# Mode mixing with the modes as stationary operand, a transpose back, and the kernel and spread stages re-pipelined over new PSUM banks

A Trainium2 kernel in raw Bass, reviewed for correctness before it was run.

## The reference

~~~python
import numpy as np
import jax
import jax.numpy as jnp
def _softmax(x, axis=-1):
    return jax.nn.softmax(x, axis=axis)
def _gelu(x):
    return jax.nn.gelu(x, approximate=True)
def _silu(x):
    return jax.nn.silu(x)
def _sigmoid(x):
    return jax.nn.sigmoid(x)
def _layernorm(x, axis=-1, eps=1e-5):
    m = jnp.mean(x, axis=axis, keepdims=True)
    v = jnp.var(x, axis=axis, keepdims=True)
    return (x - m) / jnp.sqrt(v + eps)
def _scatter_add(tgt, idx, src, axis=0):
    return tgt.at[idx].add(src)
def _segment_sum(src, seg, n):
    return jax.ops.segment_sum(src, seg, n)
kernel_name = 'mk_conv_seq_d1_conv_nhwc64_cd6556'
def setup_inputs(seed: int = 0):
    np.random.seed(seed)
    _w = jnp.asarray
    def _rec_inputs():
        import jax
        import jax.numpy as jnp
        _gk = jax.random.key(seed)
        x = -7.109e-05 + 0.9999 * jax.random.normal(jax.random.fold_in(_gk, 1), (16, 256, 256, 64), jnp.float32)
        return x
    x = _rec_inputs()
    def _L0_conv_setup():
        import jax, jax.numpy as jnp
        import numpy as np
        B, H, W, C = (16, 256, 256, 64)
        M1, M2 = (20, 20)
        key = jax.random.key(seed)
        k1, k2, k3, k4 = jax.random.split(key, 4)
        std = 5.0 / 3.0 * np.sqrt(2.0 / (C + C))
        points = jax.random.normal(k1, (B, H, W, C), dtype=jnp.float32)
        kernel_real = std * jax.random.normal(k2, (M1, M2, C, C), dtype=jnp.float32)
        kernel_imag = std * jax.random.normal(k3, (M1, M2, C, C), dtype=jnp.float32)
        w_lin = jax.random.normal(k4, (C, C), dtype=jnp.float32) / np.sqrt(C)
        return {'points': points, 'kernel_real': kernel_real, 'kernel_imag': kernel_imag, 'w_lin': w_lin}
    _L0_conv_all = _L0_conv_setup()
    _L0_conv_in = {k: v for k, v in _L0_conv_all.items() if k in ('kernel_real', 'kernel_imag', 'w_lin', )}
    del _L0_conv_all
    return {
        "x": x,
        "L0_conv_kernel_real": _L0_conv_in["kernel_real"],
        "L0_conv_kernel_imag": _L0_conv_in["kernel_imag"],
        "L0_conv_w_lin": _L0_conv_in["w_lin"],
    }
def reference(x, L0_conv_kernel_real, L0_conv_kernel_imag, L0_conv_w_lin):
    import jax
    import jax.numpy as jnp
    def _L0_conv_ref(points, kernel_real, kernel_imag, w_lin):
        import jax, jax.numpy as jnp
        import numpy as np
        B, H, W, C = (16, 256, 256, 64)
        M1, M2 = (20, 20)
        kernel = kernel_real + 1j * kernel_imag
        fft = jnp.fft.rfftn(points, axes=(1, 2))
        idx1 = jnp.concatenate([jnp.arange(H - M1 // 2, H), jnp.arange(0, M1 // 2)])
        modes = fft[:, idx1, :M2, :]
        modes = jnp.einsum('xyij,bxyj->bxyi', kernel, modes)
        Wr = W // 2 + 1
        spec = jnp.zeros((B, H, Wr, C), dtype=fft.dtype)
        spec = spec.at[:, idx1, :M2, :].set(modes)
        ifft = jnp.fft.irfftn(spec, s=(H, W), axes=(1, 2))
        return ifft + points @ w_lin.T + points
    def _gn(v, G=32, eps=1e-5):
        B_, H_, W_, C_ = v.shape
        g = v.reshape(B_, H_, W_, G, C_ // G)
        m = jnp.mean(g, axis=(1, 2, 4), keepdims=True)
        s = jnp.var(g, axis=(1, 2, 4), keepdims=True)
        return ((g - m) / jnp.sqrt(s + eps)).reshape(v.shape)
    def _ln_c(v, eps=1e-6):
        m = jnp.mean(v, axis=-1, keepdims=True)
        s = jnp.var(v, axis=-1, keepdims=True)
        return (v - m) / jnp.sqrt(s + eps)
    def _ln_t(v, eps=1e-5):
        m = jnp.mean(v, axis=-1, keepdims=True)
        s = jnp.var(v, axis=-1, keepdims=True)
        return (v - m) / jnp.sqrt(s + eps)
    def _to_tokens(v):
        B_, H_, W_, C_ = v.shape
        return v.reshape(B_, H_ * W_, C_)
    def _from_tokens(t, like):
        return t.reshape(like.shape)
    x = _L0_conv_ref(x, L0_conv_kernel_real, L0_conv_kernel_imag, L0_conv_w_lin)
    return x
_drawn_inputs = setup_inputs
def setup_inputs(seed=0):
    import zlib
    import numpy as np
    out = dict(_drawn_inputs(seed))
    spreads = {}
    factors = {}
    for name, (base, spread) in spreads.items():
        noise = np.random.default_rng([zlib.crc32(name.encode()), seed]).standard_normal(out[name].shape)
        drawn = base * np.exp(spread * noise) if base else spread * noise
        out[name] = jnp.asarray(drawn.astype(out[name].dtype))
    for name, factor in factors.items():
        out[name] = (out[name] * factor).astype(out[name].dtype)
    return out
~~~

## The kernel before

This version passed the check below.

~~~python
from contextlib import ExitStack
import concourse.bass as bass
from concourse import mybir
F32 = mybir.dt.float32
BF16 = mybir.dt.bfloat16
ALU = mybir.AluOpType
P = 128
H = W = 256
C = 64
KX = 20
KP = 11
ROWS = 2 * KP - 1
MODES_Y = 20
TILE_W = 32
TILE = TILE_W * C
SLOTS = 8
TILES = 2 * W // TILE_W
UNIT = 512
UNITS = TILES * TILE // UNIT
GROUPS = 16
BROWS = 6 * ROWS
SROWS = 3 * 2 * KX
YCOLS = 4 * 2 * KX
def wait(eng, sem, value):
    if not (isinstance(value, int) and value <= 0):
        eng.wait_ge(sem, value)
def sub(base, offset, dims):
    return bass.AP(base.tensor, base.offset + offset, [list(base.ap[0])] + dims)
def spectral_conv(nc, x, k_re, k_im, w_lin, t_h, t_w, t_id, t_sel, t_iw, t_ih, t_part, out):
    NB = x.shape[0]
    BH = NB // 2
    RB = NB * YCOLS
    SB = 2 * C * ROWS
    with ExitStack() as ctx:
        def sb(name, shape, dt):
            return ctx.enter_context(nc.sbuf_tensor(name, shape, dt))
        def sem(name):
            return ctx.enter_context(nc.semaphore(name))
        bank = [ctx.enter_context(nc.psum_tensor(f"bank{i}", [P, UNIT], F32)) for i in range(8)]
        dft_h = sb("dft_h", [P, 2, 32], F32)
        dft_w = sb("dft_w", [P, 2, 4, 2 * KX], F32)
        ident = sb("ident", [P, P], F32)
        sel = sb("sel", [P, C], BF16)
        inv_w = sb("inv_w", [SROWS, 2, W], BF16)
        inv_h = sb("inv_h", [BROWS, 2, P], BF16)
        part = sb("part", [BROWS, 2], F32)
        zero = sb("zero", [P, C], F32)
        w_nat = sb("w_nat", [P, P], F32)
        w_blk = sb("w_blk", [P, P], F32)
        ring = sb("ring", [P, SLOTS * TILE], F32)
        KN = MODES_Y * C * C // P
        kbuf = [ring[:, q * 3 * KN:(q + 1) * 3 * KN] for q in range(2)]
        at = 6 * KN
        lbuf = [ring[:, at + q * 4 * KN:at + (q + 1) * 4 * KN] for q in range(2)]
        at += 8 * KN
        ypart = ring[:, at:at + RB].bitcast(BF16)
        at += RB
        ysum = ring[:, at:at + 2 * KX * NB]
        at += 2 * KX * NB
        yrest = ring[:, at:at + 2 * KX * NB]
        at += 2 * KX * NB
        yminus = ring[:, at:at + KX * NB]
        assert at + KX * NB <= SLOTS * TILE
        half_buf = sb("half_buf", [P, 2 * P * C], BF16)
        bst = [half_buf[0:BROWS, h * P * C:(h + 1) * P * C] for h in range(2)]
        modes = half_buf[:, 0:2 * 2 * KP * KX * NB].bitcast(F32)
        spec = sb("spec", [P, max(16, NB) * SB], BF16)
        hrow = spec[:, 0:2 * 16 * W].bitcast(F32)
        hcol = spec[:, 2 * 16 * W:2 * 16 * W + 4 * ROWS * C].bitcast(F32)
        xt = sb("xt", [P, 2, UNIT], F32)
        copies = sb("copies", [SROWS, 2, 8 * BROWS], BF16)
        b1 = sb("b1", [BROWS, 2, UNIT], BF16)
        brest = sb("brest", [BROWS, 2, UNIT], F32)
        b2 = sb("b2", [BROWS, 2, UNIT], BF16)
        tables_in = sem("tables_in")
        cast_in = sem("cast_in")
        w_zeroed = sem("w_zeroed")
        w_turned = sem("w_turned")
        w_ready = sem("w_ready")
        x_in = [sem(f"x_in{s}") for s in range(SLOTS)]
        h_done = sem("h_done")
        h_evac = sem("h_evac")
        turn_done = sem("turn_done")
        turn_act = sem("turn_act")
        turn_dve = sem("turn_dve")
        w_done = sem("w_done")
        modes_in = sem("modes_in")
        k_in = [sem(f"k_in{q}") for q in range(2)]
        k_neg = sem("k_neg")
        kt_group = sem("kt_group")
        kt_act = sem("kt_act")
        kt_dve = sem("kt_dve")
        mix_done = sem("mix_done")
        yminus_in = sem("yminus_in")
        ysum_in = sem("ysum_in")
        y1_in = sem("y1_in")
        yrest_in = sem("yrest_in")
        y2_in = sem("y2_in")
        y3_in = sem("y3_in")
        zeroed = sem("zeroed")
        s_done = sem("s_done")
        s_act = sem("s_act")
        s_dve = sem("s_dve")
        xt_done = sem("xt_done")
        xt_in = sem("xt_in")
        unit_done = sem("unit_done")
        added = sem("added")
        stored = [sem(f"stored{s}") for s in range(SLOTS)]
        copies_in = sem("copies_in")
        iw_done = sem("iw_done")
        b1_in = sem("b1_in")
        brest_in = sem("brest_in")
        b2_in = sem("b2_in")
        b_in = sem("b_in")
        def slot(s):
            return ring[:, s * TILE:(s + 1) * TILE]
        def x_tile(t, b, j):
            hh, wq = j % 2, j // 2
            return t[bass.ds(b, 1), hh * P:(hh + 1) * P, wq * TILE_W:(wq + 1) * TILE_W, :].rearrange(
                "b h w c -> h (b w c)")
        block = ctx.enter_context(nc.Block())
        @block.sync
        def _(sp):
            def load(b, j):
                sp.dma_start(slot(j % SLOTS), x_tile(x, b, j)).then_inc(x_in[j % SLOTS], 16)
            for dst, src in ((dft_h, t_h), (ident, t_id)):
                sp.dma_start(dst[:], src).then_inc(tables_in, 16)
            for j in range(SLOTS):
                load(0, j)
            for dst, src in ((dft_w, t_w), (part, t_part)):
                sp.dma_start(dst[:], src).then_inc(tables_in, 16)
            sp.wait_ge(w_zeroed, 1)
            for e in range(2):
                sp.dma_start(w_nat[e * C:(e + 1) * C, e * C:(e + 1) * C], w_lin).then_inc(tables_in, 16)
            def forward(b, last):
                for t in range(TILES // 2):
                    later = t + SLOTS // 2
                    if last and later >= TILES // 2:
                        break
                    sp.wait_ge(h_done, b * (TILES // 2) + t + 1)
                    for hh in range(2):
                        if later < TILES // 2:
                            load(b, 2 * later + hh)
                        else:
                            load(b + 1, 2 * (later - TILES // 2) + hh)
            with sp.Fori(0, NB - 1) as b:
                forward(b, False)
            forward(NB - 1, True)
            def kernels(q, row, order):
                for t, src in enumerate((k_im, k_re)):
                    flat = src[bass.ds(row, 1)].rearrange("x y i j -> (x y i) j").rearrange("(s p) j -> p s j", p=P)
                    dst = kbuf[q].rearrange("p (s t j) -> p s t j", t=3, j=C)[:, :, t, :]
                    sp.dma_start(dst, flat).then_inc(k_in[q], 16)
            sp.wait_ge(h_done, NB * (TILES // 2))
            kernels(0, 10, 0)
            kernels(1, 11, 1)
            sp.wait_ge(kt_group, 6)
            kernels(0, 9, 2)
            with sp.Fori(2, 10) as k:
                minus_k = sp.snap(k * -1 + 10)
                sp.wait_ge(kt_group, 6 * (2 * k - 2))
                kernels(1, 10 + k, 2 * k - 1)
                sp.wait_ge(kt_group, 6 * (2 * k - 1))
                kernels(0, minus_k, 2 * k)
            sp.wait_ge(kt_group, 6 * 18)
            kernels(1, 0, 19)
            sp.wait_ge(s_done, 8 * 10 + 4)
            for j in range(SLOTS):
                load(0, j)
            def inverse(b, first, last):
                for j in range(TILES):
                    sp.wait_ge(added, b * UNITS + 4 * (j + 1))
                    sp.dma_start(x_tile(out, b, j), slot(j % SLOTS)).then_inc(stored[j % SLOTS], 16)
                    if (first and j == 0) or (last and j + SLOTS - 1 >= TILES):
                        continue
                    before = (j - 1) % SLOTS
                    n = 2 * b + (j - 1) // SLOTS + 1
                    sp.wait_ge(stored[before], 16 * n)
                    j2 = j + SLOTS - 1
                    load(b if j2 < TILES else b + 1, j2 % TILES)
            inverse(0, True, False)
            with sp.Fori(1, NB - 1) as b:
                inverse(b, False, False)
            inverse(NB - 1, False, True)
            for s in range(SLOTS):
                sp.wait_ge(stored[s], 16 * 2 * NB)
        @block.gpsimd
        def _(pool):
            pool.memset(w_nat[:], 0.0).then_inc(w_zeroed, 1)
            for dst, src in ((sel, t_sel), (inv_w, t_iw), (inv_h, t_ih)):
                pool.dma_start(dst[:], src).then_inc(cast_in, 16)
            pool.wait_ge(h_done, NB * (TILES // 2))
            pool.memset(ypart, 0.0).then_inc(zeroed, 1)
            pool.memset(zero[:], 0.0).then_inc(zeroed, 1)
            pool.wait_ge(zeroed, 2)
            def negate(q, count):
                pool.wait_ge(k_in[q], 32 * count)
                of = kbuf[q].rearrange("p (s t j) -> p s t j", t=3, j=C)
                pool.tensor_tensor(of[:, :, 2, :], sub(zero[:], 0, [[0, 10], [1, C]]), of[:, :, 0, :],
                                   ALU.subtract).then_inc(k_neg, 1)
            negate(0, 1)
            negate(1, 1)
            negate(0, 2)
            with pool.Fori(2, 10) as k:
                negate(1, k)
                negate(0, k + 1)
            negate(1, 10)
        @block.tensor
        def _(pe):
            pe.wait_ge(tables_in, 6 * 16)
            pe.wait_ge(cast_in, 3 * 16)
            pe.transpose(bank[7][:, 0:P], w_nat[:], ident[:]).then_inc(w_turned, 1)
            def forward(b):
                for t in range(TILES // 2):
                    for hh in range(2):
                        s = 2 * (t % (SLOTS // 2)) + hh
                        pe.wait_ge(x_in[s], 16 * (2 * b + t // (SLOTS // 2) + 1))
                    if t > 1:
                        pe.wait_ge(h_evac, b * (TILES // 2) + t - 1)
                    for hh in range(2):
                        tile = slot(2 * (t % (SLOTS // 2)) + hh).rearrange("p (w c) -> p w c", c=C)
                        for g in range(4):
                            last = pe.matmul(bank[t % 2][32 * g:32 * g + 32, :], dft_h[:, hh, :],
                                             tile[:, :, 16 * g:16 * g + 16], start=hh == 0, stop=hh == 1,
                                             tile_position=(0, 32 * g))
                    last.then_inc(h_done, 1)
                pe.wait_ge(h_evac, (b + 1) * (TILES // 2))
                for j in range(8):
                    if j >= 4:
                        pe.wait_ge(turn_act if j % 2 else turn_dve, 4 * b + (j - 4) // 2 + 1)
                    wh = j // 4
                    for q in range(4):
                        c16 = 4 * (j % 4) + q
                        last = pe.transpose(bank[2 + j % 4][:, P * q:P * (q + 1)],
                                            hrow[:, c16 * W + wh * P:c16 * W + (wh + 1) * P], ident[:])
                    last.then_inc(turn_done, 1)
                pe.wait_ge(turn_act, 4 * (b + 1))
                pe.wait_ge(turn_dve, 4 * (b + 1))
                for k in range(KP):
                    rows = [(0, k)] + [(1, KP - 1 + k)] * (k > 0)
                    todo = [(wh, sc, m) for wh in range(2) for sc, m in rows]
                    for n, (wh, sc, m) in enumerate(todo):
                        for ri in range(2):
                            last = pe.matmul(bank[6][ri * C:(ri + 1) * C, 2 * KX * k:2 * KX * (k + 1)],
                                             hcol[:, (wh * ROWS + m) * C:(wh * ROWS + m + 1) * C],
                                             dft_w[:, wh, 2 * sc + ri, :],
                                             start=n == 0, stop=n == len(todo) - 1, tile_position=(0, ri * C))
                last.then_inc(w_done, 1)
                pe.wait_ge(modes_in, b + 1)
            with pe.Fori(0, NB) as b:
                forward(b)
            def turn_kernels(q, first=False):
                q, buf = q
                pe.wait_ge(k_neg, q + 1)
                for t in range(2):
                    for j in range(3):
                        if t == 0 and not first:
                            pe.wait_ge(kt_dve, 3 * q - 2 + j)
                        if t == 1:
                            pe.wait_ge(kt_act, 3 * q + j + 1)
                        for s in range(4 * j, min(4 * j + 4, 10)):
                            last = pe.transpose(bank[j][:, P * (s - 4 * j):P * (s - 4 * j + 1)],
                                                kbuf[buf][:, (3 * s + 1 - t) * C:(3 * s + 3 - t) * C], ident[:])
                        last.then_inc(kt_group, 1)
            def mix(q, k, minus):
                q, buf = q
                pe.wait_ge(kt_act, 3 * q + 3)
                pe.wait_ge(kt_dve, 3 * q + 3)
                if minus:
                    wait(pe, yminus_in, k - 1)
                else:
                    wait(pe, ysum_in, k)
                for kx in range(KX):
                    at = ((minus * KP + k) * KX + kx) * NB
                    last = pe.matmul(bank[3 + minus][:, kx * NB:(kx + 1) * NB],
                                     lbuf[buf][:, kx * P:(kx + 1) * P],
                                     modes[:, bass.ds(at, NB)], start=True, stop=True)
                last.then_inc(mix_done, 1)
            def spread(k):
                pe.wait_ge(y3_in, k + 1)
                pe.wait_ge(y1_in, k + 1)
                zero = isinstance(k, int) and k == 0
                for i in range(4 if zero else 8):
                    row, ps, bh = i // 4, i // 2 % 2, i % 2
                    wait(pe, s_dve if bh else s_act, i // 2 if zero else 4 * k - 2 + i // 2)
                    for b in range(BH):
                        o = row * RB + (bh * BH + b) * YCOLS + ps * 2 * KX
                        last = pe.matmul(bank[5 + bh][0:SROWS, b * C:(b + 1) * C], ypart[:, o:o + SROWS],
                                         sel[:], start=True, stop=True)
                    last.then_inc(s_done, 1)
            def step(k):
                turn_kernels((2 * k, 0))
                mix((2 * k - 1, 1), k, 0)
                spread(k - 1)
                turn_kernels((2 * k + 1, 1))
                mix((2 * k, 0), k, 1)
            turn_kernels((0, 0), first=True)
            turn_kernels((1, 1))
            mix((0, 0), 0, 0)
            step(1)
            with pe.Fori(2, 10) as k:
                step(k)
            mix((19, 1), 10, 1)
            spread(9)
            spread(10)
            def turn_x(U, u):
                if u % 4 == 0:
                    j = u // 4
                    n, s = U
                    pe.wait_ge(x_in[j % SLOTS], 16 * (2 * NB + 2 * n + j // SLOTS + 1))
                n, s = U
                wait(pe, xt_in, n * UNITS + u - 1)
                base = (u // 4) % SLOTS * TILE + (u % 4) * UNIT
                for q in range(4):
                    last = pe.transpose(bank[u % 2][:, P * q:P * (q + 1)],
                                        ring[:, base + P * q:base + P * (q + 1)], ident[:])
                last.then_inc(xt_done, 1)
            def inverse_w(b, half, v):
                n = (2 * b + half) * GROUPS + v
                wait(pe, brest_in, n - 1)
                pe.wait_ge(copies_in, n + 1)
                for c in range(4):
                    for ps in range(2):
                        at = (2 * c + ps) * BROWS
                        last = pe.matmul(bank[6 + v % 2][0:BROWS, c * P:(c + 1) * P],
                                         copies[:, v % 2, at:at + BROWS],
                                         inv_w[:, ps, half * P:(half + 1) * P], start=ps == 0, stop=ps == 1)
                last.then_inc(iw_done, 1)
            def sum_unit(b, u):
                j = u // 4
                hh, wq, half = j % 2, j // 2, j // 8
                if u % (UNITS // 2) == 0:
                    pe.wait_ge(b_in, (2 * b + half + 1) * GROUPS)
                wait(pe, added, b * UNITS + u - 3)
                at = (wq % 4 * TILE_W * C) + (u % 4) * UNIT
                o = bank[2 + u % 4]
                pe.matmul(o[:], inv_h[:, hh, :], bst[half][:, at:at + UNIT], start=True, stop=False)
                pe.wait_ge(xt_in, b * UNITS + u + 1)
                for q in range(4):
                    last = pe.matmul(o[:, P * q:P * (q + 1)], xt[:, u % 2, P * q:P * (q + 1)], w_blk[:],
                                     start=False, stop=q == 3)
                last.then_inc(unit_done, 1)
            def inverse(b, last):
                for u in range(UNITS):
                    if u + 1 < UNITS:
                        turn_x((b, 0), u + 1)
                    elif not last:
                        turn_x((b + 1, 0), 0)
                    if u % 2 == 0:
                        v = u // 2 % GROUPS
                        if u < UNITS // 2:
                            inverse_w(b, 1, v)
                        elif not last:
                            inverse_w(b + 1, 0, v)
                    sum_unit(b, u)
            for v in range(GROUPS):
                inverse_w(0, 0, v)
            turn_x((0, 0), 0)
            inverse(0, False)
            with pe.Fori(1, NB - 1) as b:
                inverse(b, False)
            inverse(NB - 1, True)
        def put_turned(copy, j):
            wh = j // 4
            src = bank[2 + j % 4][:].rearrange("p (q g m) -> p q g m", q=4, g=4)[:, :, :, 0:ROWS]
            return copy(sub(hcol, wh * ROWS * C + 4 * (j % 4), [[1, 4], [16, 4], [C, ROWS]]), src)
        def put_kernels(copy, t, j, buf):
            n = min(4, 10 - 4 * j)
            src = bank[j][:, 0:n * P].rearrange("p (s m i) -> p s m i", m=2, i=C)
            return copy(sub(lbuf[buf], 4 * j * 2 * P + t * C, [[2 * P, n], [P, 2], [1, C]]), src)
        def put_spread(copy, i, k):
            row, ps, bh = i // 4, i // 2 % 2, i % 2
            kyr = k + 10 * row
            src = bank[5 + bh][0:SROWS, 0:BH * C].rearrange("p (b c) -> p b c", c=C)
            return copy(sub(spec[0:SROWS, :], kyr + bh * BH * SB + ps * ROWS, [[SB, BH], [2 * ROWS, C]]), src)
        def halves(rows, rep):
            for ri in range(2):
                yield (slice(ri * C, (ri + 1) * C),
                       sub(ypart[ri * C:(ri + 1) * C, :], rep * 2 * KX + ri * KX,
                           [[RB + (1 - 2 * ri) * KX, rows], [YCOLS, NB], [1, KX]]))
        def by_image(buf, part_slice, rows):
            return sub(buf[part_slice, :], 0, [[KX * NB, rows], [1, NB], [NB, KX]])
        @block.scalar
        def _(act):
            act.wait_ge(w_turned, 1)
            act.copy(w_blk[:], bank[7][:, 0:P]).then_inc(w_ready, 1)
            def forward(b):
                for t in range(TILES // 2):
                    act.wait_ge(h_done, b * (TILES // 2) + t + 1)
                    act.copy(sub(hrow, t * TILE_W, [[1, TILE_W], [W, 16]]),
                             bank[t % 2][:].rearrange("p (w c) -> p w c", c=16)).then_inc(h_evac, 1)
                for j in range(1, 8, 2):
                    act.wait_ge(turn_done, 8 * b + j + 1)
                    put_turned(act.copy, j).then_inc(turn_act, 1)
                act.wait_ge(w_done, b + 1)
                src = bank[6][:, 0:KP * 2 * KX].rearrange("p (k s x) -> p k s x", s=2, x=KX)
                dst = modes.rearrange("p (s k x b) -> p k s x b", s=2, k=KP, b=NB)[:, :, :, :, bass.ds(b, 1)]
                for s in range(2):
                    last = act.copy(dst[:, :, s].rearrange("p k x b -> p k (x b)"), src[:, :, s])
                last.then_inc(modes_in, 1)
            with act.Fori(0, NB) as b:
                forward(b)
            def kernels(q, buf):
                wait(act, mix_done, q - 1)
                for j in range(3):
                    act.wait_ge(kt_group, 6 * q + j + 1)
                    put_kernels(act.copy, 0, j, buf).then_inc(kt_act, 1)
            def minus(k, mixed):
                act.wait_ge(mix_done, mixed)
                act.wait_ge(ysum_in, k)
                act.copy(yminus, bank[4][:, 0:KX * NB]).then_inc(yminus_in, 1)
            def parts(k, rows, s_before):
                act.wait_ge(ysum_in, k + 1)
                wait(act, s_done, s_before)
                for rep in (1, 3):
                    for ps, dst in halves(rows, rep):
                        last = act.copy(dst, by_image(ysum, ps, rows))
                last.then_inc(y1_in, 1)
                act.wait_ge(yrest_in, k + 1)
                for ps, dst in halves(rows, 2):
                    last = act.copy(dst, by_image(yrest, ps, rows))
                last.then_inc(y2_in, 1)
                for i in range(0, 4 * rows, 2):
                    act.wait_ge(s_done, s_before + i + 1)
                    put_spread(act.copy, i, k).then_inc(s_act, 1)
            act.wait_ge(zeroed, 1)
            kernels(0, 0)
            kernels(1, 1)
            kernels(2, 0)
            parts(0, 1, 0)
            kernels(3, 1)
            with act.Fori(2, 10) as k:
                minus(k - 1, 2 * k - 1)
                kernels(2 * k, 0)
                parts(k - 1, 2, 8 * k - 12)
                kernels(2 * k + 1, 1)
            minus(9, 19)
            parts(9, 2, 8 * 9 - 4)
            minus(10, 20)
            parts(10, 2, 8 * 10 - 4)
            def take_x(b, u):
                act.wait_ge(xt_done, b * UNITS + u + 1)
                wait(act, unit_done, b * UNITS + u - 1)
                act.copy(xt[:, u % 2, :], bank[u % 2][:]).then_inc(xt_in, 1)
            def first_part(b, half, v):
                n = (2 * b + half) * GROUPS + v
                act.wait_ge(iw_done, n + 1)
                wait(act, brest_in, n - 1)
                act.copy(b1[:, v % 2, :], bank[6 + v % 2][0:BROWS, :]).then_inc(b1_in, 1)
            def second_part(b, half, v):
                n = (2 * b + half) * GROUPS + v
                act.wait_ge(brest_in, n + 1)
                wait(act, b_in, n - 1)
                act.copy(b2[:, v % 2, :], brest[:, v % 2, :]).then_inc(b2_in, 1)
            def inverse(b, last):
                for u in range(UNITS):
                    if u + 1 < UNITS:
                        take_x(b, u + 1)
                    elif not last:
                        take_x(b + 1, 0)
                    v = u // 2 % GROUPS
                    step = second_part if u % 2 else first_part
                    if u < UNITS // 2:
                        step(b, 1, v)
                    elif not last:
                        step(b + 1, 0, v)
            first_part(0, 0, 0)
            for v in range(GROUPS):
                if v + 1 < GROUPS:
                    first_part(0, 0, v + 1)
                second_part(0, 0, v)
            take_x(0, 0)
            inverse(0, False)
            with act.Fori(1, NB - 1) as b:
                inverse(b, False)
            inverse(NB - 1, True)
        @block.vector
        def _(dve):
            def exact_copy(dst, src):
                return dve.tensor_scalar(dst, src, 1.0, None, ALU.mult)
            def forward(b):
                for j in range(0, 8, 2):
                    dve.wait_ge(turn_done, 8 * b + j + 1)
                    put_turned(dve.tensor_copy, j).then_inc(turn_dve, 1)
                dve.wait_ge(w_done, b + 1)
            with dve.Fori(0, NB) as b:
                forward(b)
            def kernels(q, buf):
                wait(dve, mix_done, q - 1)
                for j in range(3):
                    dve.wait_ge(kt_group, 6 * q + 3 + j + 1)
                    put_kernels(dve.tensor_copy, 1, j, buf).then_inc(kt_dve, 1)
            yk = bank[3][:, 0:KX * NB]
            row = [ysum[:, r * KX * NB:(r + 1) * KX * NB] for r in range(2)]
            def combine(k):
                if isinstance(k, int) and k == 0:
                    dve.wait_ge(mix_done, 1)
                    dve.tensor_copy(row[0], yk).then_inc(ysum_in, 1)
                elif isinstance(k, int) and k == 10:
                    dve.wait_ge(yminus_in, 10)
                    dve.tensor_copy(row[0], yminus)
                    dve.tensor_scalar(row[1][0:C, :], yminus[0:C, :], -1.0, None, ALU.mult)
                    dve.tensor_copy(row[1][C:P, :], yminus[C:P, :]).then_inc(ysum_in, 1)
                else:
                    dve.wait_ge(mix_done, 2 * k)
                    dve.wait_ge(yminus_in, k)
                    dve.tensor_tensor(row[0], yk, yminus, ALU.add)
                    dve.tensor_tensor(row[1][0:C, :], yk[0:C, :], yminus[0:C, :], ALU.subtract)
                    dve.tensor_tensor(row[1][C:P, :], yminus[C:P, :], yk[C:P, :],
                                      ALU.subtract).then_inc(ysum_in, 1)
            def parts(k, rows, s_before):
                dve.wait_ge(y1_in, k + 1)
                for ps, y1 in halves(rows, 1):
                    last = dve.tensor_tensor(by_image(yrest, ps, rows), by_image(ysum, ps, rows), y1, ALU.subtract)
                last.then_inc(yrest_in, 1)
                dve.wait_ge(y2_in, k + 1)
                for (ps, y2), (_, y3) in zip(halves(rows, 2), halves(rows, 0)):
                    last = dve.tensor_tensor(y3, by_image(yrest, ps, rows), y2, ALU.subtract)
                last.then_inc(y3_in, 1)
                for i in range(1, 4 * rows, 2):
                    dve.wait_ge(s_done, s_before + i + 1)
                    put_spread(exact_copy, i, k).then_inc(s_dve, 1)
            kernels(0, 0)
            kernels(1, 1)
            combine(0)
            kernels(2, 0)
            parts(0, 1, 0)
            kernels(3, 1)
            with dve.Fori(2, 10) as k:
                combine(k - 1)
                kernels(2 * k, 0)
                parts(k - 1, 2, 8 * k - 12)
                kernels(2 * k + 1, 1)
            combine(9)
            parts(9, 2, 8 * 9 - 4)
            combine(10)
            parts(10, 2, 8 * 10 - 4)
            def copy_six(b, half, v):
                n = (2 * b + half) * GROUPS + v
                wait(dve, iw_done, n - 1)
                src = sub(spec[0:SROWS, :], b * SB + 8 * v * ROWS, [[ROWS, 8], [0, 6], [1, ROWS]])
                exact_copy(copies[:, v % 2, :].rearrange("p (a r k) -> p a r k", r=6, k=ROWS),
                           src).then_inc(copies_in, 1)
            def rest(b, half, v):
                n = (2 * b + half) * GROUPS + v
                dve.wait_ge(b1_in, n + 1)
                wait(dve, b_in, n - 1)
                dve.scalar_tensor_tensor(brest[:, v % 2, :], b1[:, v % 2, :], part[:, 0:1],
                                         bank[6 + v % 2][0:BROWS, :], ALU.mult, ALU.add).then_inc(brest_in, 1)
            def row_part(b, half, v):
                n = (2 * b + half) * GROUPS + v
                dve.wait_ge(b2_in, n + 1)
                dve.scalar_tensor_tensor(sub(bst[half], 4 * v, [[1, 4], [C, P]]),
                                         b2[:, v % 2, :].rearrange("p (c w) -> p c w", c=4), part[:, 1:2],
                                         brest[:, v % 2, :].rearrange("p (c w) -> p c w", c=4),
                                         ALU.mult, ALU.add).then_inc(b_in, 1)
            def add_x(b, u):
                j = u // 4
                at = j % SLOTS * TILE + (u % 4) * UNIT
                dve.wait_ge(unit_done, b * UNITS + u + 1)
                dve.tensor_tensor(ring[:, at:at + UNIT], bank[2 + u % 4][:], ring[:, at:at + UNIT],
                                  ALU.add).then_inc(added, 1)
            def inverse(b, last):
                for u in range(UNITS):
                    v = u // 2 % GROUPS
                    step = row_part if u % 2 else rest
                    if u < UNITS // 2:
                        step(b, 1, v)
                    elif not last:
                        step(b + 1, 0, v)
                    if u % 2 == 0:
                        ahead = u // 2 + 2 + GROUPS
                        if ahead < 2 * GROUPS:
                            copy_six(b, 1, ahead % GROUPS)
                        elif not last:
                            copy_six(b + 1, ahead // GROUPS - 2, ahead % GROUPS)
                    add_x(b, u)
            dve.wait_ge(s_act, 4 * 10 + 2)
            dve.wait_ge(s_dve, 4 * 10 + 2)
            copy_six(0, 0, 0)
            copy_six(0, 0, 1)
            rest(0, 0, 0)
            for v in range(GROUPS):
                if v + 2 < GROUPS:
                    copy_six(0, 0, v + 2)
                if v + 1 < GROUPS:
                    rest(0, 0, v + 1)
                row_part(0, 0, v)
            copy_six(0, 1, 0)
            copy_six(0, 1, 1)
            inverse(0, False)
            with dve.Fori(1, NB - 1) as b:
                inverse(b, False)
            inverse(NB - 1, True)
def tables():
    import numpy as np
    def parts(a):
        a = a.astype(np.float32)
        p = []
        for _ in range(3):
            p.append(((a.view(np.uint32) + 0x8000) & 0xFFFF0000).view(np.float32))
            a = a - p[-1]
        return p
    def angle(f, n):
        return 2 * np.pi * (np.outer(f, n) % 256) / 256
    n = np.arange(256)
    k, kx = np.arange(KP), np.arange(KX)
    row_h = np.concatenate([np.cos(angle(k, n)), np.sin(angle(k[1:], n))])
    t_h = np.zeros((P, 2, 32), np.float32)
    t_h[:, :, 0:ROWS] = row_h.reshape(ROWS, 2, P).transpose(2, 1, 0)
    c, s = np.cos(angle(kx, n)), np.sin(angle(kx, n))
    v = np.stack([np.stack([c, c]), np.stack([-s, -s]), np.stack([-s, s]), np.stack([-c, c])])
    t_w = v.reshape(4, 2 * KX, 2, P).transpose(3, 2, 0, 1).astype(np.float32)
    weight = np.where(kx == 0, 1.0, 2.0)[:, None] / (H * W)
    g = parts(np.concatenate([weight * c, -weight * s]))
    t_iw = np.stack([np.concatenate([g[0], g[0], g[0]]), np.concatenate([g[1], g[1], g[2]])], 1)
    f = parts(row_h)
    t_ih = np.concatenate([f[0], f[0], f[0], f[1], f[1], f[2]]).reshape(BROWS, 2, P)
    p = np.array([[0, 0], [-1, 0], [-1, -1], [0, 0], [-1, 0], [0, 0]], np.float32)
    t_part = np.repeat(p, ROWS, axis=0)
    t_sel = np.concatenate([np.eye(C), np.eye(C)]).astype(np.float32)
    return dict(t_h=t_h, t_w=t_w, t_id=np.eye(P, dtype=np.float32), t_sel=t_sel, t_iw=t_iw, t_ih=t_ih, t_part=t_part)
def kernel(x, L0_conv_kernel_real, L0_conv_kernel_imag, L0_conv_w_lin):
    import numpy as np
    import concourse.bacc as bacc
    from concourse.bass_utils import run_bass_kernel_spmd
    nc = bacc.Bacc("TRN2", target_bir_lowering=False, num_devices=1)
    given = dict(x=x, k_re=L0_conv_kernel_real, k_im=L0_conv_kernel_imag, w_lin=L0_conv_w_lin)
    arrays, args = {}, {}
    for name, a in {**given, **tables()}.items():
        a = np.ascontiguousarray(a)
        arrays[f"in_{name}"] = a
        args[name] = nc.dram_tensor(f"in_{name}", a.shape, mybir.dt.from_np(a.dtype), kind="ExternalInput").ap()
    args["out"] = nc.dram_tensor("out_y", args["x"].shape, F32, kind="ExternalOutput").ap()
    spectral_conv(nc, **args)
    r = run_bass_kernel_spmd(nc, [arrays], core_ids=[0])
    return r.results[0]["out_y"]
~~~

## The change

The change swaps the operands of the mixing matmul. The modes, staged into `mstat`, become a 32-column stationary operand, and the turned kernels stream as 128 columns, so four `kx` share the array through `tile_position=(0, 32 * g)`. The result is evacuated to `mixed`, transposed back to channels by images, and landed in `yplus` and `yminus`. Kernel transposes shrink to banks 0 and 1, mixing takes banks 2 and 3, turning 4 and 5, and spreading 6 and 7. The split into BF16 parts and the spread then run one or two steps behind the mixing.

~~~diff
--- before.py
+++ after.py
@@ -58,13 +58,21 @@
         ysum = ring[:, at:at + 2 * KX * NB]
         at += 2 * KX * NB
         yrest = ring[:, at:at + 2 * KX * NB]
         at += 2 * KX * NB
+        yplus = ring[:, at:at + KX * NB]
+        at += KX * NB
         yminus = ring[:, at:at + KX * NB]
-        assert at + KX * NB <= SLOTS * TILE
+        at += KX * NB
+        mixed = [ring[:, at + q * KX // 4 * P:at + (q + 1) * KX // 4 * P] for q in range(2)]
+        at += 2 * KX // 4 * P
+        mstat = [ring[:, at + q * (KX + 1) * NB:at + (q + 1) * (KX + 1) * NB] for q in range(2)]
+        assert at + 2 * (KX + 1) * NB <= SLOTS * TILE
         half_buf = sb("half_buf", [P, 2 * P * C], BF16)
         bst = [half_buf[0:BROWS, h * P * C:(h + 1) * P * C] for h in range(2)]
         modes = half_buf[:, 0:2 * 2 * KP * KX * NB].bitcast(F32)
+        beyond = half_buf[:, 2 * 2 * KP * KX * NB:2 * (2 * KP * KX + 1) * NB].bitcast(F32)
+        modes_on = half_buf[:, 0:2 * (2 * KP * KX + 1) * NB].bitcast(F32)
         spec = sb("spec", [P, max(16, NB) * SB], BF16)
         hrow = spec[:, 0:2 * 16 * W].bitcast(F32)
         hcol = spec[:, 2 * 16 * W:2 * 16 * W + 4 * ROWS * C].bitcast(F32)
         xt = sb("xt", [P, 2, UNIT], F32)
@@ -89,10 +97,14 @@
         k_neg = sem("k_neg")
         kt_group = sem("kt_group")
         kt_act = sem("kt_act")
         kt_dve = sem("kt_dve")
+        mix_part = sem("mix_part")
         mix_done = sem("mix_done")
-        yminus_in = sem("yminus_in")
+        mixed_dve = sem("mixed_dve")
+        mixed_act = sem("mixed_act")
+        y_turned = sem("y_turned")
+        y_in = sem("y_in")
         ysum_in = sem("ysum_in")
         y1_in = sem("y1_in")
         yrest_in = sem("yrest_in")
         y2_in = sem("y2_in")
@@ -186,14 +198,15 @@
                 sp.wait_ge(stored[s], 16 * 2 * NB)
         @block.gpsimd
         def _(pool):
             pool.memset(w_nat[:], 0.0).then_inc(w_zeroed, 1)
+            pool.memset(beyond, 0.0).then_inc(zeroed, 1)
             for dst, src in ((sel, t_sel), (inv_w, t_iw), (inv_h, t_ih)):
                 pool.dma_start(dst[:], src).then_inc(cast_in, 16)
             pool.wait_ge(h_done, NB * (TILES // 2))
             pool.memset(ypart, 0.0).then_inc(zeroed, 1)
             pool.memset(zero[:], 0.0).then_inc(zeroed, 1)
-            pool.wait_ge(zeroed, 2)
+            pool.wait_ge(zeroed, 3)
             def negate(q, count):
                 pool.wait_ge(k_in[q], 32 * count)
                 of = kbuf[q].rearrange("p (s t j) -> p s t j", t=3, j=C)
                 pool.tensor_tensor(of[:, :, 2, :], sub(zero[:], 0, [[0, 10], [1, C]]), of[:, :, 0, :],
@@ -253,30 +266,41 @@
                 q, buf = q
                 pe.wait_ge(k_neg, q + 1)
                 for t in range(2):
                     for j in range(3):
-                        if t == 0 and not first:
-                            pe.wait_ge(kt_dve, 3 * q - 2 + j)
-                        if t == 1:
-                            pe.wait_ge(kt_act, 3 * q + j + 1)
+                        if t == 0 and j < 2 and not first:
+                            pe.wait_ge(kt_dve, 3 * q - j)
+                        elif t == 0 and j == 2:
+                            pe.wait_ge(kt_act, 3 * q + 1)
+                        elif t == 1:
+                            pe.wait_ge(*((kt_act, 3 * q + 3), (kt_act, 3 * q + 2), (kt_dve, 3 * q + 1))[j])
                         for s in range(4 * j, min(4 * j + 4, 10)):
-                            last = pe.transpose(bank[j][:, P * (s - 4 * j):P * (s - 4 * j + 1)],
+                            last = pe.transpose(bank[(3 * t + j) % 2][:, P * (s - 4 * j):P * (s - 4 * j + 1)],
                                                 kbuf[buf][:, (3 * s + 1 - t) * C:(3 * s + 3 - t) * C], ident[:])
                         last.then_inc(kt_group, 1)
-            def mix(q, k, minus):
+            def mix(q):
                 q, buf = q
                 pe.wait_ge(kt_act, 3 * q + 3)
                 pe.wait_ge(kt_dve, 3 * q + 3)
-                if minus:
-                    wait(pe, yminus_in, k - 1)
-                else:
-                    wait(pe, ysum_in, k)
+                wait(pe, mixed_dve, q)
+                wait(pe, mixed_act, q)
                 for kx in range(KX):
-                    at = ((minus * KP + k) * KX + kx) * NB
-                    last = pe.matmul(bank[3 + minus][:, kx * NB:(kx + 1) * NB],
-                                     lbuf[buf][:, kx * P:(kx + 1) * P],
-                                     modes[:, bass.ds(at, NB)], start=True, stop=True)
+                    g, kh = kx % 4, kx // 4
+                    o = bank[2 + kh // 4][32 * g:32 * g + 2 * NB, kh % 4 * P:(kh % 4 + 1) * P]
+                    last = pe.matmul(o, mstat[buf][:, kx * NB:(kx + 2) * NB], lbuf[buf][:, kx * P:(kx + 1) * P],
+                                     start=True, stop=True, tile_position=(0, 32 * g))
+                    if kx == 15:
+                        last.then_inc(mix_part, 1)
                 last.then_inc(mix_done, 1)
+            def turn_mixed(q):
+                q, buf = q
+                pe.wait_ge(mixed_dve, q + 1)
+                pe.wait_ge(mixed_act, q + 1)
+                wait(pe, y_in, q)
+                for kh in range(KX // 4):
+                    last = pe.transpose(bank[4 + kh // 4][:, kh % 4 * P:(kh % 4 + 1) * P],
+                                        mixed[buf][:, kh * P:(kh + 1) * P], ident[:])
+                last.then_inc(y_turned, 1)
             def spread(k):
                 pe.wait_ge(y3_in, k + 1)
                 pe.wait_ge(y1_in, k + 1)
                 zero = isinstance(k, int) and k == 0
@@ -284,24 +308,31 @@
                     row, ps, bh = i // 4, i // 2 % 2, i % 2
                     wait(pe, s_dve if bh else s_act, i // 2 if zero else 4 * k - 2 + i // 2)
                     for b in range(BH):
                         o = row * RB + (bh * BH + b) * YCOLS + ps * 2 * KX
-                        last = pe.matmul(bank[5 + bh][0:SROWS, b * C:(b + 1) * C], ypart[:, o:o + SROWS],
+                        last = pe.matmul(bank[6 + bh][0:SROWS, b * C:(b + 1) * C], ypart[:, o:o + SROWS],
                                          sel[:], start=True, stop=True)
                     last.then_inc(s_done, 1)
             def step(k):
                 turn_kernels((2 * k, 0))
-                mix((2 * k - 1, 1), k, 0)
-                spread(k - 1)
+                mix((2 * k - 1, 1))
+                turn_mixed((2 * k - 2, 0))
+                if not (isinstance(k, int) and k == 1):
+                    spread(k - 2)
                 turn_kernels((2 * k + 1, 1))
-                mix((2 * k, 0), k, 1)
+                mix((2 * k, 0))
+                turn_mixed((2 * k - 1, 1))
             turn_kernels((0, 0), first=True)
             turn_kernels((1, 1))
-            mix((0, 0), 0, 0)
+            mix((0, 0))
             step(1)
-            with pe.Fori(2, 10) as k:
+            step(2)
+            with pe.Fori(3, 10) as k:
                 step(k)
-            mix((19, 1), 10, 1)
+            mix((19, 1))
+            turn_mixed((18, 0))
+            spread(8)
+            turn_mixed((19, 1))
             spread(9)
             spread(10)
             def turn_x(U, u):
                 if u % 4 == 0:
@@ -365,14 +396,14 @@
             src = bank[2 + j % 4][:].rearrange("p (q g m) -> p q g m", q=4, g=4)[:, :, :, 0:ROWS]
             return copy(sub(hcol, wh * ROWS * C + 4 * (j % 4), [[1, 4], [16, 4], [C, ROWS]]), src)
         def put_kernels(copy, t, j, buf):
             n = min(4, 10 - 4 * j)
-            src = bank[j][:, 0:n * P].rearrange("p (s m i) -> p s m i", m=2, i=C)
+            src = bank[(3 * t + j) % 2][:, 0:n * P].rearrange("p (s m i) -> p s m i", m=2, i=C)
             return copy(sub(lbuf[buf], 4 * j * 2 * P + t * C, [[2 * P, n], [P, 2], [1, C]]), src)
         def put_spread(copy, i, k):
             row, ps, bh = i // 4, i // 2 % 2, i % 2
             kyr = k + 10 * row
-            src = bank[5 + bh][0:SROWS, 0:BH * C].rearrange("p (b c) -> p b c", c=C)
+            src = bank[6 + bh][0:SROWS, 0:BH * C].rearrange("p (b c) -> p b c", c=C)
             return copy(sub(spec[0:SROWS, :], kyr + bh * BH * SB + ps * ROWS, [[SB, BH], [2 * ROWS, C]]), src)
         def halves(rows, rep):
             for ri in range(2):
                 yield (slice(ri * C, (ri + 1) * C),
@@ -399,46 +430,82 @@
                     last = act.copy(dst[:, :, s].rearrange("p k x b -> p k (x b)"), src[:, :, s])
                 last.then_inc(modes_in, 1)
             with act.Fori(0, NB) as b:
                 forward(b)
-            def kernels(q, buf):
+            def kernels(q, buf, s, k):
                 wait(act, mix_done, q - 1)
+                at = (s * KP + k) * KX * NB
+                act.copy(mstat[buf], modes_on[:, bass.ds(at, (KX + 1) * NB)])
                 for j in range(3):
                     act.wait_ge(kt_group, 6 * q + j + 1)
                     put_kernels(act.copy, 0, j, buf).then_inc(kt_act, 1)
-            def minus(k, mixed):
-                act.wait_ge(mix_done, mixed)
-                act.wait_ge(ysum_in, k)
-                act.copy(yminus, bank[4][:, 0:KX * NB]).then_inc(yminus_in, 1)
-            def parts(k, rows, s_before):
+            def take_mixed(q, buf):
+                act.wait_ge(mix_done, q + 1)
+                wait(act, y_turned, q - 1)
+                act.copy(mixed[buf][:, 4 * P:], bank[3][:, 0:P]).then_inc(mixed_act, 1)
+            def take_turned(q, dst, used):
+                act.wait_ge(y_turned, q + 1)
+                wait(act, ysum_in, used)
+                for part_bank, n in ((4, 16), (5, 4)):
+                    src = bank[part_bank][:, 0:32 * n].rearrange("p (x b) -> p x b", b=32)[:, :, 0:NB]
+                    at = (part_bank - 4) * 16 * NB
+                    last = act.copy(dst[:, at:at + n * NB].rearrange("p (x b) -> p x b", b=NB), src)
+                last.then_inc(y_in, 1)
+            def first_parts(k, rows, s_before):
                 act.wait_ge(ysum_in, k + 1)
                 wait(act, s_done, s_before)
                 for rep in (1, 3):
                     for ps, dst in halves(rows, rep):
                         last = act.copy(dst, by_image(ysum, ps, rows))
                 last.then_inc(y1_in, 1)
+            def second_parts(k, rows):
                 act.wait_ge(yrest_in, k + 1)
                 for ps, dst in halves(rows, 2):
                     last = act.copy(dst, by_image(yrest, ps, rows))
                 last.then_inc(y2_in, 1)
+            def take_spread(k, rows, s_before):
                 for i in range(0, 4 * rows, 2):
                     act.wait_ge(s_done, s_before + i + 1)
                     put_spread(act.copy, i, k).then_inc(s_act, 1)
-            act.wait_ge(zeroed, 1)
-            kernels(0, 0)
-            kernels(1, 1)
-            kernels(2, 0)
-            parts(0, 1, 0)
-            kernels(3, 1)
-            with act.Fori(2, 10) as k:
-                minus(k - 1, 2 * k - 1)
-                kernels(2 * k, 0)
-                parts(k - 1, 2, 8 * k - 12)
-                kernels(2 * k + 1, 1)
-            minus(9, 19)
-            parts(9, 2, 8 * 9 - 4)
-            minus(10, 20)
-            parts(10, 2, 8 * 10 - 4)
+            def step(k):
+                first, second = isinstance(k, int) and k == 1, isinstance(k, int) and k == 2
+                kernels(2 * k, 0, 1, k)
+                take_mixed(2 * k - 1, 1)
+                take_turned(2 * k - 2, yplus if first else yminus, k - 1)
+                if not first:
+                    take_spread(k - 2, 1 if second else 2, 0 if second else 8 * k - 20)
+                first_parts(k - 1, 1 if first else 2, 0 if first else 8 * k - 12)
+                kernels(2 * k + 1, 1, *((0, k + 1)))
+                take_mixed(2 * k, 0)
+                take_turned(2 * k - 1, yplus, k)
+                second_parts(k - 1, 1 if first else 2)
+            act.wait_ge(zeroed, 3)
+            kernels(0, 0, 0, 0)
+            kernels(1, 1, 0, 1)
+            take_mixed(0, 0)
+            step(1)
+            step(2)
+            with act.Fori(3, 9) as k:
+                step(k)
+            kernels(18, 0, 1, 9)
+            take_mixed(17, 1)
+            take_turned(16, yminus, 8)
+            take_spread(7, 2, 8 * 7 - 4)
+            first_parts(8, 2, 8 * 8 - 4)
+            kernels(19, 1, 1, 10)
+            take_mixed(18, 0)
+            take_turned(17, yplus, 9)
+            second_parts(8, 2)
+            take_mixed(19, 1)
+            take_turned(18, yminus, 9)
+            take_spread(8, 2, 8 * 8 - 4)
+            first_parts(9, 2, 8 * 9 - 4)
+            take_turned(19, yminus, 10)
+            second_parts(9, 2)
+            take_spread(9, 2, 8 * 9 - 4)
+            first_parts(10, 2, 8 * 10 - 4)
+            second_parts(10, 2)
+            take_spread(10, 2, 8 * 10 - 4)
             def take_x(b, u):
                 act.wait_ge(xt_done, b * UNITS + u + 1)
                 wait(act, unit_done, b * UNITS + u - 1)
                 act.copy(xt[:, u % 2, :], bank[u % 2][:]).then_inc(xt_in, 1)
@@ -489,53 +556,72 @@
                 wait(dve, mix_done, q - 1)
                 for j in range(3):
                     dve.wait_ge(kt_group, 6 * q + 3 + j + 1)
                     put_kernels(dve.tensor_copy, 1, j, buf).then_inc(kt_dve, 1)
-            yk = bank[3][:, 0:KX * NB]
+            def take_mixed(q, buf):
+                dve.wait_ge(mix_part, q + 1)
+                wait(dve, y_turned, q - 1)
+                dve.tensor_copy(mixed[buf][:, 0:4 * P], bank[2][:]).then_inc(mixed_dve, 1)
             row = [ysum[:, r * KX * NB:(r + 1) * KX * NB] for r in range(2)]
             def combine(k):
                 if isinstance(k, int) and k == 0:
-                    dve.wait_ge(mix_done, 1)
-                    dve.tensor_copy(row[0], yk).then_inc(ysum_in, 1)
+                    dve.wait_ge(y_in, 1)
+                    dve.tensor_copy(row[0], yplus).then_inc(ysum_in, 1)
                 elif isinstance(k, int) and k == 10:
-                    dve.wait_ge(yminus_in, 10)
+                    dve.wait_ge(y_in, 20)
                     dve.tensor_copy(row[0], yminus)
                     dve.tensor_scalar(row[1][0:C, :], yminus[0:C, :], -1.0, None, ALU.mult)
                     dve.tensor_copy(row[1][C:P, :], yminus[C:P, :]).then_inc(ysum_in, 1)
                 else:
-                    dve.wait_ge(mix_done, 2 * k)
-                    dve.wait_ge(yminus_in, k)
-                    dve.tensor_tensor(row[0], yk, yminus, ALU.add)
-                    dve.tensor_tensor(row[1][0:C, :], yk[0:C, :], yminus[0:C, :], ALU.subtract)
-                    dve.tensor_tensor(row[1][C:P, :], yminus[C:P, :], yk[C:P, :],
+                    dve.wait_ge(y_in, 2 * k + 1)
+                    dve.tensor_tensor(row[0], yplus, yminus, ALU.add)
+                    dve.tensor_tensor(row[1][0:C, :], yplus[0:C, :], yminus[0:C, :], ALU.subtract)
+                    dve.tensor_tensor(row[1][C:P, :], yminus[C:P, :], yplus[C:P, :],
                                       ALU.subtract).then_inc(ysum_in, 1)
-            def parts(k, rows, s_before):
+            def rests(k, rows):
                 dve.wait_ge(y1_in, k + 1)
                 for ps, y1 in halves(rows, 1):
                     last = dve.tensor_tensor(by_image(yrest, ps, rows), by_image(ysum, ps, rows), y1, ALU.subtract)
                 last.then_inc(yrest_in, 1)
+            def third_parts(k, rows):
                 dve.wait_ge(y2_in, k + 1)
                 for (ps, y2), (_, y3) in zip(halves(rows, 2), halves(rows, 0)):
                     last = dve.tensor_tensor(y3, by_image(yrest, ps, rows), y2, ALU.subtract)
                 last.then_inc(y3_in, 1)
+            def take_spread(k, rows, s_before):
                 for i in range(1, 4 * rows, 2):
                     dve.wait_ge(s_done, s_before + i + 1)
                     put_spread(exact_copy, i, k).then_inc(s_dve, 1)
+            def step(k):
+                first, second = isinstance(k, int) and k == 1, isinstance(k, int) and k == 2
+                kernels(2 * k, 0)
+                if not first:
+                    third_parts(k - 2, 1 if second else 2)
+                take_mixed(2 * k - 1, 1)
+                combine(k - 1)
+                if not first:
+                    take_spread(k - 2, 1 if second else 2, 0 if second else 8 * k - 20)
+                kernels(2 * k + 1, 1)
+                rests(k - 1, 1 if first else 2)
+                take_mixed(2 * k, 0)
             kernels(0, 0)
             kernels(1, 1)
-            combine(0)
-            kernels(2, 0)
-            parts(0, 1, 0)
-            kernels(3, 1)
-            with dve.Fori(2, 10) as k:
-                combine(k - 1)
-                kernels(2 * k, 0)
-                parts(k - 1, 2, 8 * k - 12)
-                kernels(2 * k + 1, 1)
+            take_mixed(0, 0)
+            step(1)
+            step(2)
+            with dve.Fori(3, 10) as k:
+                step(k)
+            third_parts(8, 2)
+            take_mixed(19, 1)
             combine(9)
-            parts(9, 2, 8 * 9 - 4)
+            take_spread(8, 2, 8 * 8 - 4)
+            rests(9, 2)
+            third_parts(9, 2)
+            take_spread(9, 2, 8 * 9 - 4)
             combine(10)
-            parts(10, 2, 8 * 10 - 4)
+            rests(10, 2)
+            third_parts(10, 2)
+            take_spread(10, 2, 8 * 10 - 4)
             def copy_six(b, half, v):
                 n = (2 * b + half) * GROUPS + v
                 wait(dve, iw_done, n - 1)
                 src = sub(spec[0:SROWS, :], b * SB + 8 * v * ROWS, [[ROWS, 8], [0, 6], [1, ROWS]])
~~~

## The check

The check is the build for the chip, then a run in the instruction-level simulator with its race detector on. The run must end, and the outputs must be finite and agree with the reference within bounds. The ways it can end:

A. it passes
B. a data race: two accesses to the same memory (SBUF, PSUM or DRAM) that nothing orders, a PSUM bank conflict among them
C. a semaphore race: a wait that different increments can meet, or an increment or clear that is not ordered with a wait and can change what the wait sees
D. deadlock or hang: instructions wait on each other for ever, whether the build finds the cycle, the simulator stops, or the run times out
E. NaN or inf turns up in an output or on the way
F. wrong values: finite, but they differ from the reference by more than the check allows
G. a read of memory that was never written or still holds another tile's data, or an access out of bounds
H. the build refuses the kernel: no space, an operand or instruction that the hardware rules do not allow, or a check of the builder such as low-precision accumulation
I. the chip stops the program with an error

## The review, before the run

**Space and layout.**
- With NB=16 the ring offsets are: `yplus` 12800, `yminus` 13120, `mixed` 13440 (2×640), `mstat` 14720 (2×336). They end at 15392, within 16384.
- `modes_on` has 7056 floats. The largest read starts at (11+10)·320 = 6720 and takes 336, so it ends exactly there. `beyond` fills the last 16.
- `kx = 4*kh+g` lands in partitions 32g to 32g+15 and comes back from the transpose at column 32·kx+b. `take_turned` reads exactly that. The 16 spare rows are finite values that nobody uses.
- `mixed` is written in full: bank 2 (512 columns) plus 128 columns of bank 3.

**Banks 0/1.** Group 3t+j uses bank (3t+j)%2.
- Group 0 waits `kt_dve` 3q, which covers all earlier DVE reads.
- Group 2 waits `kt_act` 3q+1, group 3 waits 3q+3 (this also covers group 4), and group 5 waits `kt_dve` 3q+1.
- The waits for j=1 are looser than the ones just before them, so they are harmless.

**Banks 2–7.**
- `mix(q)` waits `mixed_dve` and `mixed_act` at q. `turn_mixed(q)` waits `y_in` at q.
- Banks 6 and 7 keep one reader each, through `s_act` and `s_dve`.
- Bank 7's early `w_blk` copy precedes `h_evac` on ScalarE, so it is closed.

**Counts.**
- `y_in` goes up once per q, 20 in all. `combine(k)` waits 2k+1, and `combine(10)` waits 20.
- Reuse of `yplus` waits `ysum_in` k. Reuse of `yminus` waits k-1, with tail values 8, 9, 10. All match the last reader.
- `s_done` before spread k is 8k-4. `8*k-20` is right for k-2, and `8*k-12` is right for refilling after it.
- The unrolled tail on ScalarE equals step 9, with `kernels(19, 1, 1, 10)` choosing minus row 10.

**Deadlock.** Walking PE, ScalarE and VectorE through steps 1 to 3 and the tail finds no cycle. `turn_mixed(19)` precedes `spread(9)`, which needs it through `take_turned(19)` and `second_parts(9)`.

**VectorE reuse of its own data.** `ysum`, `yrest` and part 0 of `ypart` are rewritten only after `y2_in` or `s_done` has come back through another engine. Two-input operations start both inputs on the same partition.

**Numerics.** Both products stay FP32 and the transposes are exact, so only the operand roles change.

**Least trusted: ScalarE reading `modes`.**
- Before the change only PE read `modes`, after `pe.wait_ge(modes_in, b + 1)`. Now `kernels` on ScalarE does `act.copy(mstat[buf], modes_on[:, bass.ds(at, (KX + 1) * NB)])`, and ScalarE itself writes `modes` at the end of `forward(b)`.
- The first call is `kernels(0, 0, 0, 0)`. Its `wait(act, mix_done, q - 1)` is -1 and emits nothing, and the copy stands before the first `kt_group` wait.
- The only wait between the last trip's `modes` write and this read is `act.wait_ge(zeroed, 3)`. Pool's third increment depends on `h_done` 128, which is earlier than `w_done` 16 and the write itself.
- Nothing therefore carries `modes_in` 16 back to ScalarE. The read covers floats 0 to 335, including columns for b=15 written two ScalarE instructions earlier.
- From `kernels(1, ...)` on, `kt_group` supplies the order, because PE had waited `modes_in`.

Program order is not completion order here. The Trainium skill's page "VectorE: DVE Perf Modes" says a same-engine read after write needs a semaphore, and cites a ScalarE result read stale.

The old code respects this everywhere it was checked. `wait(dve, b_in, n - 1)` in `rest`, `dve.wait_ge(s_dve, 4 * 10 + 2)` and Pool's wait on `zeroed` are all waits on an engine's own semaphore. No unguarded same-engine hazard was found in the passing version. A wait on `modes_in` for NB before the first `kernels` would close this gap.

The doubt is whether the detector treats in-order ScalarE instructions as ordered. If it does, the values are right and the kernel passes.

Chances: A 33, B 57, C 1, D 2, E 1, F 2, G 1, H 2, I 1.
Forecast: B.

## The result

The version failed with a data race.

~~~text
RaceCondition: Single-core race (core 0)
READ(half_buf) without proper synchronization with prior op WRITE(half_buf) which is Activation instruction #224, but this READ is only synchronized with Activation instructions through #223.
Prior Instruction I-5337 : ACT TensorCopy out=[dt.float32@half_buf_set:R[Activation_tmp_5340][[8192, 128], [16, 220]]] in=[dt.float32@bank6_set:[[512, 128], [40, 11], [1, 20]]] 
Current Instruction I-5352 : ACT TensorCopy wait:S[zeroed]>=3 out=[dt.float32@ring_set+14720:[[16384, 128], [1, 336]]] in=[dt.float32@half_buf_set:[[8192, 128], [1, 336]]] 
~~~

## The repair

A later version passed the same check. Against the failing version:

~~~diff
--- before.py
+++ after.py
@@ -268,11 +268,11 @@
                 for t in range(2):
                     for j in range(3):
                         if t == 0 and j < 2 and not first:
-                            pe.wait_ge(kt_dve, 3 * q - j)
+                            pe.wait_ge(kt_dve, 3 * q - 1 + j)
                         elif t == 0 and j == 2:
                             pe.wait_ge(kt_act, 3 * q + 1)
                         elif t == 1:
-                            pe.wait_ge(*((kt_act, 3 * q + 3), (kt_act, 3 * q + 2), (kt_dve, 3 * q + 1))[j])
+                            pe.wait_ge(*((kt_act, 3 * q + 2), (kt_act, 3 * q + 3), (kt_dve, 3 * q + 1))[j])
                         for s in range(4 * j, min(4 * j + 4, 10)):
                             last = pe.transpose(bank[(3 * t + j) % 2][:, P * (s - 4 * j):P * (s - 4 * j + 1)],
                                                 kbuf[buf][:, (3 * s + 1 - t) * C:(3 * s + 3 - t) * C], ident[:])
@@ -466,7 +466,7 @@
                 for i in range(0, 4 * rows, 2):
                     act.wait_ge(s_done, s_before + i + 1)
                     put_spread(act.copy, i, k).then_inc(s_act, 1)
-            def step(k):
+            def step(k, minus_ten=False):
                 first, second = isinstance(k, int) and k == 1, isinstance(k, int) and k == 2
                 kernels(2 * k, 0, 1, k)
                 take_mixed(2 * k - 1, 1)
@@ -474,11 +474,12 @@
                 if not first:
                     take_spread(k - 2, 1 if second else 2, 0 if second else 8 * k - 20)
                 first_parts(k - 1, 1 if first else 2, 0 if first else 8 * k - 12)
-                kernels(2 * k + 1, 1, *((0, k + 1)))
+                kernels(2 * k + 1, 1, int(minus_ten), k + 1)
                 take_mixed(2 * k, 0)
                 take_turned(2 * k - 1, yplus, k)
                 second_parts(k - 1, 1 if first else 2)
             act.wait_ge(zeroed, 3)
+            act.wait_ge(modes_in, NB)
             kernels(0, 0, 0, 0)
             kernels(1, 1, 0, 1)
             take_mixed(0, 0)
@@ -486,15 +487,7 @@
             step(2)
             with act.Fori(3, 9) as k:
                 step(k)
-            kernels(18, 0, 1, 9)
-            take_mixed(17, 1)
-            take_turned(16, yminus, 8)
-            take_spread(7, 2, 8 * 7 - 4)
-            first_parts(8, 2, 8 * 8 - 4)
-            kernels(19, 1, 1, 10)
-            take_mixed(18, 0)
-            take_turned(17, yplus, 9)
-            second_parts(8, 2)
+            step(9, minus_ten=True)
             take_mixed(19, 1)
             take_turned(18, yminus, 9)
             take_spread(8, 2, 8 * 8 - 4)
~~~

## Which parts matter

Each of these was run through the same check:

- only the part of the repair at lines 271 to 271 (from `pe.wait_ge(kt_dve, 3 * q - j)`) of the failing version: failed with a data race, as before
- only the part of the repair at lines 275 to 275 (from `pe.wait_ge(*((kt_act, 3 * q + 3), (kt_act, 3 * q + 2), (kt_dve, 3 * q `) of the failing version: failed with a data race, as before
- only the part of the repair at lines 469 to 469 (from `def step(k):`) of the failing version: failed with a data race, as before
- only the part of the repair at lines 482 to 482 (from `kernels(0, 0, 0, 0)`) of the failing version: passed the check

## Why

The fault is a read after write inside ScalarE with no semaphore between the two. At the end of each `forward(b)`, ScalarE writes image b's column of `modes` with two copies: `last = act.copy(dst[:, :, s].rearrange("p k x b -> p k (x b)"), src[:, :, s])` for s = 0 and 1. Only the second carries `last.then_inc(modes_in, 1)`.

The changed code then has ScalarE read the same bytes in `act.copy(mstat[buf], modes_on[:, bass.ds(at, (KX + 1) * NB)])`. Before the change only PE read `modes`, after `pe.wait_ge(modes_in, b + 1)`.

The message matches this. The prior operation reads `bank6_set` at offset 0, so it is the s = 0 copy. The current operation writes `ring_set+14720`, which is `mstat[0]`, and reads 336 floats from the start of `half_buf`. That is `kernels(0, 0, 0, 0)`, with `at` = 0.

The numbers can be counted out, taking ScalarE's compute instructions as numbered from 1. The `w_blk` copy is #1. Each forward trip has 8 `h_evac` copies, 4 turned copies and 2 `modes` copies, 14 in all. The trip b = 15 therefore starts at #212, its last `put_turned` is #223, its s = 0 copy is #224 and its s = 1 copy is #225.

"Through #223" also follows. ScalarE's last useful wait was `act.wait_ge(w_done, b + 1)`. PE raised `w_done` in that trip after `pe.wait_ge(turn_act, 4 * (b + 1))`, which covers #223 and nothing later.

Nothing after that carries #224 back. Inside `kernels(0, ...)`, `wait(act, mix_done, q - 1)` has the value -1 and emits nothing. `act.wait_ge(zeroed, 3)` is met by Pool memsets that need at most `h_done` 128, which PE reaches before the last `w_done`. The `kt_group` waits would carry the order, since PE has waited for `modes_in`, but they stand after the copy. They do cover the later `mstat` copies, `kernels(1, ...)` included.

The write covers floats 15, 31, ... up to 3519 and the read covers 0 to 335. They overlap in 21 floats, all of image 15. The s = 1 copy of image 15 starts at float 3535 and does not overlap this read.

The repair line that matters is `act.wait_ge(modes_in, NB)` before `kernels(0, 0, 0, 0)`; that part alone passed. It is a real cure. The read now waits for the increment on the last `modes` copy, which comes after the racing copy in ScalarE's order, and PE already relied on that same increment for both copies.

The other parts have nothing to do with the failure:
- The new `kt_dve` and `kt_act` thresholds were each run alone and still raced. Before and after, every bank 0 or 1 group waits at least for its last reader. The repair only lets the first group of a bank pair start sooner.
- The `def step(k, minus_ten=False)` line alone also raced.
- `int(minus_ten)` and `step(9, minus_ten=True)` fold the hand-unrolled tail back into `step`. Written out with k = 9, the calls and counts are the same.

The evidence does not show the output values of the failing version, because the check stopped at the race.

## On a chip

Harm is possible but not shown: the Trainium skill's page "VectorE: DVE Perf Modes" reports stale same-engine reads with no semaphore on trn2, mostly on VectorE and, for ScalarE, only for an accumulator output used as the next operation's scale. It also says one intervening VectorE operation removed the effect, and here the s = 1 copy stands between while the overlap is the first 21 of 220 written elements, so a stale read looks less likely than in the measured cases. If it did occur, some of image 15's modes for k = 0 could be wrong in `mstat[0]`.

## The review in hindsight

The forecast was right in letter and place. The deciding step was to ask which engine now reads `modes` and what carries its own write back to it: "Nothing therefore carries `modes_in` 16 back to ScalarE." It rested on evaluating the guard at q = 0 as -1 and on tracing `zeroed` back to `h_done` 128. It also identified the read range and the write two ScalarE instructions earlier, as the message shows.

Its reading of the looser `kt_dve` and `kt_act` waits for j = 1 as harmless agrees with the run of the part at line 482 alone, which kept those waits and passed. The named remedy, a wait on `modes_in` for NB, is the part that passed alone.

One small looseness: the skill page's ScalarE case is an accumulator output used as a scale operand, which is narrower than the review's "a ScalarE result read stale".

## What to carry to other kernels

When a change moves the read of a buffer to another engine, list every wait that the old reader had and check that the new reader has its equivalent, even where the new reader is also the writer. In this check, program order on one engine did not order a read after a write; a wait on the completion semaphore did. Evaluate each guard at the first trip, where a helper that drops values of zero or less can leave no wait at all, and see whether the read stands before the first wait that would have covered it.
